# Shorter start-up of the macaron layer: score lead ramp in the first phase, earlier first FFN, split rotary step

A Trainium2 kernel in raw Bass, reviewed for correctness before it was run.

## The reference

~~~python
import numpy as np
import jax
import jax.numpy as jnp
def _softmax(x, axis=-1):
    return jax.nn.softmax(x, axis=axis)
def _gelu(x):
    return jax.nn.gelu(x, approximate=True)
def _silu(x):
    return jax.nn.silu(x)
def _sigmoid(x):
    return jax.nn.sigmoid(x)
def _layernorm(x, axis=-1, eps=1e-05):
    m = jnp.mean(x, axis=axis, keepdims=True)
    v = jnp.var(x, axis=axis, keepdims=True)
    return (x - m) / jnp.sqrt(v + eps)
def _scatter_add(tgt, idx, src, axis=0):
    return tgt.at[idx].add(src)
def _segment_sum(src, seg, n):
    return jax.ops.segment_sum(src, seg, n)
kernel_name = 'mk_macaron_d1_jaxref_r8_245403'
def setup_inputs(seed: int=0):
    np.random.seed(seed)
    _w = jnp.asarray
    def _L0_attn_setup():
        import jax, jax.numpy as jnp
        import numpy as np
        HIDDEN = 128
        N_HEADS = 16
        D_HEAD = HIDDEN // N_HEADS
        def _rope(q, k):
            B, H, N, d = q.shape
            inv_freq = 1.0 / 10000.0 ** (jnp.arange(0, d, 2, dtype=jnp.float32) / d)
            pos = jnp.arange(N, dtype=jnp.float32)
            thetas = pos[:, None] * inv_freq[None, :]
            cos, sin = (jnp.cos(thetas), jnp.sin(thetas))
            def rot(x):
                xp = x.reshape(B, H, N, d // 2, 2)
                xx, xy = (xp[..., 0], xp[..., 1])
                rx = xx * cos - xy * sin
                ry = xx * sin + xy * cos
                return jnp.stack([rx, ry], axis=-1).reshape(B, H, N, d)
            return (rot(q), rot(k))
        key = jax.random.key(seed)
        ks = jax.random.split(key, 9)
        B, N, Hd = (4, 256, HIDDEN)
        s = 1.0 / np.sqrt(Hd)
        return {'x': jax.random.normal(ks[0], (B, N, Hd), jnp.float32), 'Wq': jax.random.normal(ks[1], (Hd, Hd), jnp.float32) * s, 'bq': jax.random.normal(ks[2], (Hd,), jnp.float32) * 0.02, 'Wk': jax.random.normal(ks[3], (Hd, Hd), jnp.float32) * s, 'bk': jax.random.normal(ks[4], (Hd,), jnp.float32) * 0.02, 'Wv': jax.random.normal(ks[5], (Hd, Hd), jnp.float32) * s, 'bv': jax.random.normal(ks[6], (Hd,), jnp.float32) * 0.02, 'Wo': jax.random.normal(ks[7], (Hd, Hd), jnp.float32) * s, 'bo': jax.random.normal(ks[8], (Hd,), jnp.float32) * 0.02}
    _L0_attn_in = _L0_attn_setup()
    def _L0_ffn_setup():
        import jax, jax.numpy as jnp
        import numpy as np
        EPS = 1e-05
        def _quantize(W):
            gamma = jnp.mean(jnp.abs(W))
            return jnp.clip(jnp.round(W / (gamma + EPS)), -1.0, 1.0)
        key = jax.random.key(seed)
        k_x, k_w1, k_b1, k_w2, k_b2 = jax.random.split(key, 5)
        n_embd = 128
        d_ff = 4 * n_embd
        B, S = (4, 512)
        bound1 = 1.0 / np.sqrt(n_embd)
        bound2 = 1.0 / np.sqrt(d_ff)
        x = jax.random.normal(k_x, (B, S, n_embd), dtype=jnp.float32)
        W1 = jax.random.uniform(k_w1, (d_ff, n_embd), jnp.float32, -bound1, bound1)
        b1 = jax.random.uniform(k_b1, (d_ff,), jnp.float32, -bound1, bound1)
        W2 = jax.random.uniform(k_w2, (n_embd, d_ff), jnp.float32, -bound2, bound2)
        b2 = jax.random.uniform(k_b2, (n_embd,), jnp.float32, -bound2, bound2)
        return {'x': x, 'W1': W1, 'b1': b1, 'W2': W2, 'b2': b2}
    _L0_ffn_in = _L0_ffn_setup()
    _d = {'L0_attn_x': _L0_attn_in['x'], 'L0_attn_Wq': _L0_attn_in['Wq'], 'L0_attn_bq': _L0_attn_in['bq'], 'L0_attn_Wk': _L0_attn_in['Wk'], 'L0_attn_bk': _L0_attn_in['bk'], 'L0_attn_Wv': _L0_attn_in['Wv'], 'L0_attn_bv': _L0_attn_in['bv'], 'L0_attn_Wo': _L0_attn_in['Wo'], 'L0_attn_bo': _L0_attn_in['bo'], 'L0_ffn_W1': _L0_ffn_in['W1'], 'L0_ffn_b1': _L0_ffn_in['b1'], 'L0_ffn_W2': _L0_ffn_in['W2'], 'L0_ffn_b2': _L0_ffn_in['b2']}
    _x0 = _d['L0_attn_x']
    _d['L0_attn_x'] = jax.random.normal(jax.random.fold_in(jax.random.key(seed), 1), (8, 512, 128), dtype=_x0.dtype)
    del _x0
    return _d
def reference(L0_attn_x, L0_attn_Wq, L0_attn_bq, L0_attn_Wk, L0_attn_bk, L0_attn_Wv, L0_attn_bv, L0_attn_Wo, L0_attn_bo, L0_ffn_W1, L0_ffn_b1, L0_ffn_W2, L0_ffn_b2):
    def _L0_attn_ref(x, Wq, bq, Wk, bk, Wv, bv, Wo, bo):
        import jax, jax.numpy as jnp
        import numpy as np
        HIDDEN = 128
        N_HEADS = 16
        D_HEAD = HIDDEN // N_HEADS
        def _rope(q, k):
            B, H, N, d = q.shape
            inv_freq = 1.0 / 10000.0 ** (jnp.arange(0, d, 2, dtype=jnp.float32) / d)
            pos = jnp.arange(N, dtype=jnp.float32)
            thetas = pos[:, None] * inv_freq[None, :]
            cos, sin = (jnp.cos(thetas), jnp.sin(thetas))
            def rot(x):
                xp = x.reshape(B, H, N, d // 2, 2)
                xx, xy = (xp[..., 0], xp[..., 1])
                rx = xx * cos - xy * sin
                ry = xx * sin + xy * cos
                return jnp.stack([rx, ry], axis=-1).reshape(B, H, N, d)
            return (rot(q), rot(k))
        B, N, _ = x.shape
        H, d = (N_HEADS, D_HEAD)
        q = (x @ Wq.T + bq).reshape(B, N, H, d).transpose(0, 2, 1, 3)
        k = (x @ Wk.T + bk).reshape(B, N, H, d).transpose(0, 2, 1, 3)
        v = (x @ Wv.T + bv).reshape(B, N, H, d).transpose(0, 2, 1, 3)
        q, k = _rope(q, k)
        scores = jnp.einsum('bhnd,bhmd->bhnm', q, k) / jnp.sqrt(jnp.asarray(d, x.dtype))
        attn = jax.nn.softmax(scores, axis=-1)
        out = jnp.einsum('bhnm,bhmd->bhnd', attn, v)
        out = out.transpose(0, 2, 1, 3).reshape(B, N, H * d)
        return out @ Wo.T + bo
    def _L0_ffn_ref(x, W1, b1, W2, b2):
        import jax, jax.numpy as jnp
        import numpy as np
        EPS = 1e-05
        def _quantize(W):
            gamma = jnp.mean(jnp.abs(W))
            return jnp.clip(jnp.round(W / (gamma + EPS)), -1.0, 1.0)
        Wq1 = _quantize(W1)
        Wq2 = _quantize(W2)
        h = jax.nn.relu(jnp.einsum('bsd,fd->bsf', x, Wq1) + b1)
        out = jnp.einsum('bsf,df->bsd', h, Wq2) + b2
        return out
    x = L0_attn_x
    x = x + 0.5 * _L0_ffn_ref(_layernorm(x, axis=-1), L0_ffn_W1, L0_ffn_b1, L0_ffn_W2, L0_ffn_b2)
    x = x + _L0_attn_ref(_layernorm(x, axis=-1), L0_attn_Wq, L0_attn_bq, L0_attn_Wk, L0_attn_bk, L0_attn_Wv, L0_attn_bv, L0_attn_Wo, L0_attn_bo)
    x = x + 0.5 * _L0_ffn_ref(_layernorm(x, axis=-1), L0_ffn_W1, L0_ffn_b1, L0_ffn_W2, L0_ffn_b2)
    return x
_drawn_inputs = setup_inputs
def setup_inputs(seed=0):
    import zlib
    import numpy as np
    out = dict(_drawn_inputs(seed))
    spreads = {}
    factors = {'L0_attn_Wq': 8.0,
     'L0_attn_bq': 8.0,
     'L0_attn_Wk': 8.0,
     'L0_attn_bk': 8.0,
     'L0_attn_Wv': 7.37,
     'L0_attn_bv': 33.914,
     'L0_attn_Wo': 8.0,
     'L0_attn_bo': 200.0,
     'L0_ffn_b1': 8.0,
     'L0_ffn_b2': 59.625}
    for name, (base, spread) in spreads.items():
        noise = np.random.default_rng([zlib.crc32(name.encode()), seed]).standard_normal(out[name].shape)
        drawn = base * np.exp(spread * noise) if base else spread * noise
        out[name] = jnp.asarray(drawn.astype(out[name].dtype))
    for name, factor in factors.items():
        out[name] = (out[name] * factor).astype(out[name].dtype)
    return out
~~~

## The kernel before

This version passed the check below.

Parts that the change does not touch are left out, as marked.

~~~python
from contextlib import ExitStack
import numpy as np
import concourse.bass as bass
from concourse import mybir
ALU = mybir.AluOpType
ACT = mybir.ActivationFunctionType
AX_X = mybir.AxisListType.X
F32 = mybir.dt.float32
F16 = mybir.dt.float16
BF16 = mybir.dt.bfloat16
P = 128
B, S, D = 8, 512, 128
H = 16
DH = D // H
F = 512
T = S // P
FT = F // P
NST = 2
NSC = 3
QUAD = 4
NQ = H // QUAD
LEAD = 7
PARTS = 3
ROWS = PARTS * PARTS * DH
LN_EPS = 1e-5
Q_EPS = 1e-5
SCALE = float(DH) ** -0.5
STACK_DMAS = 1 + PARTS
STACK_LANDED = 16 * STACK_DMAS
SIDE = {
    (0, 0): ("attn_T", 0, 0), (0, 2): ("heads_T", 0, 1),
    (1, 0): ("k", 0, 0), (1, 2): ("max_T", 0, 1),
    (2, 1): ("ffn1_T", 0, 1), (2, 2): ("q", 0, 0),
    (3, 1): ("ffn1_up", 0, 1), (3, 2): ("ffn1_up", 1, 0),
    (4, 0): ("ffn1_up", 2, 1), (4, 1): ("ffn1_up", 3, 0), (4, 2): ("heads_T", 0, 1),
    (5, 0): ("ffn1_down", 0, 0), (5, 1): ("out_T", 0, 1), (5, 2): ("max_T", 0, 1),
    (6, 0): ("ffn1_down", 1, 0), (6, 1): ("out", 0, 1),
    (7, 0): ("ffn1_down", 2, 0), (7, 1): ("ffn1_down", 3, 0),
    (8, 1): ("ffn2_T", 0, 1),
    (9, 0): ("heads_T", 0, 1), (9, 1): ("ffn2_up", 0, 0), (9, 2): ("max_T", 0, 1),
# ... lines 41 to 47 left out
LN = {(0, 1): ("stats", "ffn1"), (1, 2): ("apply_first", "ffn1"), (2, 0): ("apply_rest", "ffn1"),
    (6, 1): ("stats", "ffn2"), (7, 2): ("apply_first", "ffn2"), (8, 0): ("apply_rest", "ffn2"),
    (11, 0): ("stats", "attn"), (14, 0): ("apply_first", "attn"), (14, 1): ("apply_rest", "attn"),
}
class Phase:
    def __init__(self, i, core=True, next_max=True, ffn1=True, proj=True, post=True):
        self.i, self.core, self.next_max, self.ffn1, self.proj, self.post = i, core, next_max, ffn1, proj, post
    def batch(self, kind):
        return self.i + {"ffn1": 2, "proj": 1, "post": -1}[kind]
    def side(self, step, slot):
        found = SIDE.get((step, slot))
        if found is None:
            return None
        name, arg, bank = found
        if name == "max_T":
            quad = self.i * NQ + (step // QUAD + 1)
            on = self.core and (step < H - QUAD or self.next_max)
            return (name, arg, quad, bank) if on else None
        if name == "heads_T":
            quad = self.i * NQ + step // QUAD - 2
            on = self.post if step < 2 * QUAD else self.core
            return (name, (step // QUAD - 2) % NQ, quad, bank) if on else None
        kind = {"ffn1": "ffn1", "ffn2": "post", "out": "post"}.get(name.split("_")[0], "proj")
        on = {"ffn1": self.ffn1, "proj": self.proj, "post": self.post}[kind]
        return (name, arg, self.batch(kind), bank) if on else None
    def ln(self, step, slot):
        found = LN.get((step, slot))
        if found is None:
            return None
        what, which = found
        kind = {"ffn1": "ffn1", "attn": "ffn1", "ffn2": "post"}[which]
        on = {"ffn1": self.ffn1, "post": self.post}[kind]
        return (what, which, self.batch(kind)) if on else None
    def last_side(self, bank):
        found = [self.side(s, c) for s in range(H) for c in range(3)]
        return [x for x in found if x and x[3] == bank][-1]
def first_ffn(j):
    return ([("ffn1_T", 0, j, 0)] + [("ffn1_up", n, j, 1 - n % 2) for n in range(FT)]
            + [("ffn1_down", n, j, 1) for n in range(T)])
PROLOGUE = (first_ffn(0) + [("attn_T", 0, 0, 0), ("k", 0, 0, 1), ("q", 0, 0, 0), ("v", 0, 0, 1)] + first_ffn(1))
FIRST = dict(post=False)
BEFORE_LAST = dict(ffn1=False)
LAST = dict(next_max=False, ffn1=False, proj=False)
DRAIN = dict(core=False, next_max=False, ffn1=False, proj=False)
LOOP = (1, B - 2)
def wait(engine, semaphore, value):
    if not isinstance(value, int) or value > 0:
        engine.wait_ge(semaphore, value)
def phases(loop):
    yield Phase(0, **FIRST)
# ... lines 98 to 102 left out
def macaron_layer(nc, x, wq, bq, wk, bk, wv, bv, wo, bo, w1, b1, w2, b2, ident, rope_cos, rope_sin, out):
    with ExitStack() as ctx:
        def sb(name, shape, dt=F32):
            return ctx.enter_context(nc.sbuf_tensor(name, shape, dt))
        def psum(name, shape, dt=F32):
            return ctx.enter_context(nc.psum_tensor(name, shape, dt))
        def sem(name):
            return ctx.enter_context(nc.semaphore(name))
# ... lines 111 to 163 left out
        scratch = {n: nc.dram_tensor(f"{n}_scratch", [DH, PARTS, H, S], BF16, kind="Internal").ap() for n in "qk"}
# ... lines 165 to 223 left out
        s_stored = sem("y_stored")
        s_gate = {n: sem(f"gate_{n}") for n in ("sp", "pe", "dve", "pool")}
        def alone(engine, name, semaphore, value):
            if not isinstance(value, int) or value > 0:
                engine.wait_ge(semaphore, value)
                if not isinstance(value, int):
                    engine.sem_inc(s_gate[name])
        CONST_DMAS = 10
        SPLIT_STEPS = 5
        ROPE_STEPS = 7
        def side_read(name, arg, index, bank):
            if name == "max_T":
                return s_maxT, index + 1
            if name == "heads_T":
                return s_attn, index + 1
            if name in ("q", "k"):
                return s_qk[name], index + 1
            if name in ("ffn1_up", "ffn2_up"):
                return s_hid[name[:4]], index * FT + (arg + 1)
            if name in ("ffn1_T", "ffn2_T"):
                return s_lo[name[:4]], index + 1
            return {"attn_T": s_xT, "v": s_v_next, "out_T": s_outT, "out": s_x2,
                    "ffn1_down": s_x1, "ffn2_down": s_y}[name], index + 1
        block = ctx.enter_context(nc.Block())
        def bank_of(n, banks):
            return 1 if n == H * T - 1 and (n + 1) % banks == 1 else n % banks
        def bank_used(n, banks):
            last = n - 1
            while bank_of(last % (H * T), banks) != bank_of(n, banks):
                last -= 1
            return last + 1
        def batch_rows(j):
            return resid[:, bass.ds(j * T, T), :]
        def tile_rows(j, t):
            return resid[:, bass.ds(j * T + t, 1), :].rearrange("p o d -> p (o d)")
        def rotate(engine, gate, n, j):
            done = j * ROPE_STEPS
            engine.wait_ge(s_qk[n], j + 1)
            other, count = ("q", done) if n == "k" else ("k", done + ROPE_STEPS)
            wait(engine, s_rope[other], count)
            engine.tensor_tensor(rope_a[:], qk[n][:], cos_t[:], ALU.mult).then_inc(s_rope[n], 1)
            engine.wait_ge(s_swap[n], (j + 1) * 32)
            engine.tensor_tensor(rope_b[:], qk_swap[n][:], sin_t[:], ALU.mult).then_inc(s_rope[n], 1)
            engine.wait_ge(s_rope[n], done + 2)
            engine.tensor_tensor(rope_a[:], rope_a[:], rope_b[:], ALU.add).then_inc(s_rope[n], 1)
            engine.wait_ge(s_rope[n], done + 3)
            alone(engine, gate, s_scratch[n], j * 16)
            engine.tensor_scalar(qk_parts[n][:, 0, :], rope_a[:], 1.0, 0.0, ALU.mult, ALU.add).then_inc(s_rope[n], 1)
            engine.wait_ge(s_rope[n], done + 4)
            engine.tensor_tensor(rope_b[:], rope_a[:], qk_parts[n][:, 0, :], ALU.subtract).then_inc(s_rope[n], 1)
            alone(engine, gate, s_rope[n], done + 5)
            engine.tensor_scalar(qk_parts[n][:, 1, :], rope_b[:], 1.0, 0.0, ALU.mult, ALU.add).then_inc(s_rope[n], 1)
            engine.wait_ge(s_rope[n], done + 6)
            engine.tensor_tensor(qk_parts[n][:, 2, :], rope_b[:], qk_parts[n][:, 1, :], ALU.subtract).then_inc(s_rope[n], 1)
        @block.sync
        def _(sp):
# ... lines 280 to 297 left out
            def to_scratch(n, j):
                alone(sp, "sp", s_rope[n], (j + 1) * ROPE_STEPS)
                wait(sp, s_stack, j * (NQ * STACK_LANDED))
                sp.dma_start(scratch[n].rearrange("d c h t -> h d c t"), qk_parts[n][:]).then_inc(s_scratch[n], 16)
            def stack(j, g):
# ... lines 303 to 305 left out
                alone(sp, "sp", s_scoresT, j * (H * T) + T * (QUAD * (g + 1) - H))
                wait(sp, s_stack, (j * NQ + g) * STACK_LANDED)
                src = scratch["q"][:, :, hs, :].rearrange("d c h t -> (d c) (h t)")
                src = bass.AP(src.tensor, src.offset, [[0, PARTS]] + [list(y) for y in src.ap])
                sp.dma_start(q_stack[0:ROWS, hs, :].rearrange("p h t -> p (h t)"), src).then_inc(s_stack, 16)
                for a in range(PARTS):
                    src = scratch["k"][:, a, hs, :].rearrange("d h t -> d (h t)")
                    src = bass.AP(src.tensor, src.offset, [list(src.ap[0]), [0, PARTS], list(src.ap[1])])
                    rows_a = slice(a * DH * PARTS, (a + 1) * DH * PARTS)
                    sp.dma_start(k_stack[rows_a, hs, :].rearrange("p h t -> p (h t)"), src).then_inc(s_stack, 16)
            def max_row(i, g):
                alone(sp, "sp", s_maxT, i * NQ + (g + 1))
                wait(sp, s_maxrow, (i * NQ + g) * 16)
                sp.dma_start(q_stack[ROWS:ROWS + PARTS, g * QUAD:(g + 1) * QUAD, :], max_T[:]).then_inc(s_maxrow, 16)
            sp.wait_ge(s_k_fill, 1)
# ... lines 321 to 323 left out
            to_scratch("q", 0)
            for g in range(NQ):
                stack(0, g)
            max_row(0, 0)
            for ph in phases(sp.Fori):
                i = ph.i
                if ph.proj:
                    swap("k", i + 1)
                if ph.core:
                    max_row(i, 1)
                if ph.proj:
                    swap("q", i + 1)
                    to_scratch("k", i + 1)
                    to_scratch("q", i + 1)
                if ph.core:
                    max_row(i, 2)
                if ph.proj:
                    stack(i + 1, 0)
                    stack(i + 1, 1)
                if ph.core:
                    max_row(i, 3)
                if ph.proj:
                    stack(i + 1, 2)
                if ph.next_max:
                    max_row(i + 1, 0)
                if ph.post:
                    alone(sp, "sp", s_y, i)
                    sp.dma_start(out[bass.ds(i - 1, 1)].rearrange("b (p t) d -> p (b t) d", t=T),
                                 batch_rows(i - 1)).then_inc(s_stored, 16)
                if ph.proj:
                    stack(i + 1, 3)
            sp.wait_ge(s_stored, 16 * B)
        @block.tensor
        def _(pe):
            def scores_of(i, s, tiles):
                if s % QUAD == 0 and 0 in tiles:
                    pe.wait_ge(s_stack, (i * NQ + (s // QUAD + 1)) * STACK_LANDED)
                for t in tiles:
                    n = s * T + t
                    wait(pe, s_max, i * (H * T) + bank_used(n, NSC))
                    pe.matmul(scores[:, bank_of(n, NSC), :], q_stack[0:ROWS, s, t * P:(t + 1) * P], k_stack[0:ROWS, s, :],
                              start=True, stop=True).then_inc(s_scores, 1)
            def scores_T_of(i, s, t):
                n = s * T + t
                if s % QUAD == 0 and t == 0:
                    pe.wait_ge(s_maxrow, (i * NQ + (s // QUAD + 1)) * 16)
                wait(pe, s_exp, i * (H * T) + bank_used(n, NST))
                pe.matmul(scores_T[:, bank_of(n, NST), :], k_stack[0:ROWS + PARTS, s, t * P:(t + 1) * P],
                          q_stack[0:ROWS + PARTS, s, :], start=True, stop=True).then_inc(s_scoresT, 1)
            def values(quad, g, kt):
                if kt == 0:
                    pe.wait_ge(s_exp, (quad + 1) * (T * QUAD))
                    pe.wait_ge(s_v_heads, quad + 1)
                    wait(pe, s_heads, quad)
                for j in range(QUAD):
                    mm = pe.matmul(heads_acc[32 * j:32 * j + 32, :], v_heads[:, kt, g * QUAD + j, :],
# ... lines 380 to 382 left out
            last = [None, None]
            def side_work(use):
                if use is None:
                    return
                name, arg, index, b = use
                if last[b] is not None and not (name.endswith("_down") and arg):
                    pe.wait_ge(*side_read(*last[b]))
                last[b] = use
                which = name.split("_")[0]
                if name == "max_T":
                    alone(pe, "pe", s_split, (index + 1) * SPLIT_STEPS)
                    pe.transpose(side[:, b, :].bitcast(BF16)[0:PARTS * QUAD * T, 0:P], max_parts[:].rearrange("p c n -> p (c n)"),
                                 ident_b[:]).then_inc(s_maxT_psum, 1)
                elif name == "heads_T":
                    pe.wait_ge(s_heads, index + 1)
                    for t in range(T):
                        mm = pe.transpose(side[:, b, t * P:(t + 1) * P], heads[:, t * P:(t + 1) * P], ident_f[:])
                    mm.then_inc(s_headsT, 1)
                elif name == "out_T":
                    pe.wait_ge(s_attn, (index + 1) * NQ)
                    for t in range(T):
                        mm = pe.transpose(side[:, b, t * P:(t + 1) * P],
                                          attn_out[:, t, :, :].rearrange("p h d -> p (h d)"), ident_f[:])
                    mm.then_inc(s_outT_psum, 1)
                elif name in ("ffn1_T", "attn_T", "ffn2_T"):
                    pe.wait_ge(s_normed[which], (index + 1) * T)
                    for t in range(T):
# ... lines 410 to 415 left out
                elif name in ("v", "out"):
                    lhs, w = (x_T, 2) if name == "v" else (attn_T, 3)
                    pe.wait_ge(s_xT if name == "v" else s_outT, index + 1)
                    for t in range(T):
                        mm = pe.matmul(side[:, b, t * P:(t + 1) * P], lhs[:, t * P:(t + 1) * P], w_proj[:, w, :],
                                       start=True, stop=True)
                    mm.then_inc(s_v_psum if name == "v" else s_out_psum, 1)
                elif name.endswith("_up"):
                    pe.wait_ge(s_lo[which], index + 1)
                    for n, part in enumerate((x_hi, x_lo)):
                        mm = pe.matmul(side[:, b, :], w1_q[:, arg * P:(arg + 1) * P], part[:], start=(n == 0), stop=(n == 1))
                    mm.then_inc(s_up[which], 1)
                elif name.endswith("_down"):
                    if arg == 0:
                        pe.wait_ge(s_hid[which], (index + 1) * FT)
                    for n in range(FT):
                        mm = pe.matmul(side[:, b, arg * P:(arg + 1) * P], hidden[:, n, arg * P:(arg + 1) * P],
                                       w2_q[:, n, :], start=(n == 0), stop=(n == FT - 1))
                    if arg == T - 1:
                        mm.then_inc(s_down[which], 1)
            pe.wait_ge(s_abs, 2)
            pe.wait_ge(s_ones, 1)
            pe.matmul(side[:, 0, 0:2], ones_f[:], abs_sum[:], start=True, stop=True).then_inc(s_gamma, 1)
            pe.wait_ge(s_thr, 1)
            pe.wait_ge(s_wq, 2)
            pe.wait_ge(s_ident_b, 1)
            pe.wait_ge(s_ident, 16)
            for use in PROLOGUE:
                if use[0] == "k":
                    pe.wait_ge(s_const, 16 * CONST_DMAS)
                side_work(use)
            for s in range(LEAD):
                scores_of(0, s, (0, 1, 2, 3))
                if s == QUAD:
                    side_work(("max_T", 0, 0, 0))
            for ph in phases(pe.Fori):
                i = ph.i
                if not isinstance(i, int) or i > 0:
                    last[:] = [Phase(i - 1, **(LAST if ph.i is B else {})).last_side(b) for b in range(2)]
                for s in range(H):
                    ahead = ph.core and (s < H - LEAD or ph.next_max)
                    ia, sa = (i, s + LEAD) if s < H - LEAD else (i + 1, s + LEAD - H)
                    def scores_pair(t):
                        if ph.core:
                            scores_T_of(i, s, t)
                        if ahead:
                            scores_of(ia, sa, (t,))
                    scores_pair(0)
                    if ph.core:
                        scores_T_of(i, s, 1)
                    side_work(ph.side(s, 0))
                    if ahead:
                        scores_of(ia, sa, (1,))
                    if ph.post if s < QUAD else ph.core:
                        values(i * NQ + (s // QUAD - 1), (s // QUAD - 1) % NQ, s % QUAD)
                    if ahead:
                        scores_of(ia, sa, (2,))
                    if ph.core:
                        scores_T_of(i, s, 2)
                    side_work(ph.side(s, 1))
                    scores_pair(3)
                    side_work(ph.side(s, 2))
        @block.scalar
        def _(act):
            def side_part(use):
                if use is None:
                    return
                name, arg, index, b = use
                which = name.split("_")[0]
                if name == "max_T":
                    act.wait_ge(s_maxT_psum, index + 1)
                    wait(act, s_maxrow, index * 16)
                    act.activation(max_T[:], side[:, b, :].bitcast(BF16)[0:PARTS * QUAD * T, 0:P], ACT.Copy).then_inc(s_maxT, 1)
                elif name == "attn_T":
                    act.wait_ge(s_T["attn"], index + 1)
                    act.activation(x_T[:], side[:, b, :], ACT.Copy).then_inc(s_xT, 1)
                elif name in ("ffn1_T", "ffn2_T"):
                    act.wait_ge(s_T[which], index + 1)
                    act.activation(x_hi[:], side[:, b, :], ACT.Copy).then_inc(s_hi[which], 1)
                elif name in ("q", "k"):
                    act.wait_ge(s_qk_psum[name], index + 1)
                    wait(act, s_rope[name], index * ROPE_STEPS)
                    n = "qk".index(name)
                    act.activation(qk[name][:], side[:, b, :], ACT.Identity, bias=bqk_col[:, n:n + 1]).then_inc(s_qk[name], 1)
# ... lines 500 to 505 left out
            def exps(i, s, t):
                n = s * T + t
                if s % QUAD == 0 and t == 0:
                    wait(act, s_pv, i * NQ + (s // QUAD - 1))
                act.wait_ge(s_scoresT, i * (H * T) + (n + 1))
                act.activation(probs[:, s % (2 * QUAD), t, :], scores_T[:, bank_of(n, NST), :], ACT.Exp,
                               scale=SCALE).then_inc(s_exp, 1)
            def take_heads(quad):
                act.wait_ge(s_pv, quad + 1)
                wait(act, s_headsT, quad)
                act.activation(heads[:], heads_acc[:], ACT.Copy).then_inc(s_heads, 1)
            act.dma_start(w1_raw[:], w1).then_inc(s_w1, 16)
            act.dma_start(w2_raw[:], w2.rearrange("(n p) d -> p n d", p=P)).then_inc(s_w2, 16)
# ... lines 519 to 529 left out
            for ph in phases(act.Fori):
                i = ph.i
                for s in range(H):
                    if s % QUAD == 0 and (ph.post if s < 2 * QUAD else ph.core):
                        take_heads(i * NQ + (s // QUAD - 2))
                    if ph.core:
                        exps(i, s, 0)
                    if ph.core:
                        exps(i, s, 1)
                    side_part(ph.side(s, 0))
                    if ph.core:
                        exps(i, s, 2)
                    side_part(ph.side(s, 1))
                    if ph.core:
                        exps(i, s, 3)
                    side_part(ph.side(s, 2))
        @block.vector
        def _(dve):
            def ln_stats(n, j):
                if n == "ffn1":
                    dve.wait_ge(*((s_x0, 16) if isinstance(j, int) and j == 0 else (s_x, 16 * (B - 1))))
                else:
                    alone(dve, "dve", s_x1 if n == "attn" else s_x2, j + 1)
                for t in range(T):
                    dve.bn_stats(stats[n][:, t, :], tile_rows(j, t)).then_inc(s_stats[n], 1)
                alone(dve, "dve", s_stats[n], (j + 1) * T)
                for t in range(T):
                    dve.bn_aggr(mean_var[n][:, t, :], stats[n][:, t, :]).then_inc(s_var[n], 1)
            def ln_apply(n, j, tiles):
                if 0 in tiles:
                    dve.wait_ge(s_rstd[n], j + 1)
                    dve.wait_ge(s_var[n], (j + 1) * T)
                    wait(dve, s_T[n], j)
                for t in tiles:
                    dve.tensor_scalar(normed[n][:, t, :], tile_rows(j, t), mean_var[n][:, t, 0:1],
                                      rstd[n][:, t:t + 1], ALU.subtract, ALU.mult).then_inc(s_normed[n], 1)
            def norm(use):
                if use is not None:
                    what, n, j = use
                    if what == "stats":
                        ln_stats(n, j)
                    else:
                        ln_apply(n, j, {"apply": range(T), "apply_first": range(T // 2),
                                        "apply_rest": range(T // 2, T)}[what])
            def max_of(i, s, tiles):
                for t in tiles:
                    dve.wait_ge(s_scores, (i * H + s) * T + (t + 1))
                    if s % QUAD == 0 and t == 0:
                        wait(dve, s_split, (i * NQ + s // QUAD) * SPLIT_STEPS)
                    c = (s % QUAD) * T + t
                    dve.tensor_reduce(maxima[:, c:c + 1], scores[:, bank_of(s * T + t, NSC), :], AX_X, ALU.max).then_inc(s_max, 1)
            def split_max(quad):
                n = quad * SPLIT_STEPS
                dve.wait_ge(s_max, (quad + 1) * (QUAD * T))
                wait(dve, s_maxT_psum, quad)
                dve.tensor_copy(max_parts[:, 0, :], maxima[:]).then_inc(s_split, 1)
                dve.wait_ge(s_split, n + 1)
                dve.tensor_tensor(max_rest[:], maxima[:], max_parts[:, 0, :], ALU.subtract).then_inc(s_split, 1)
                dve.wait_ge(s_split, n + 2)
                dve.tensor_copy(max_parts[:, 1, :], max_rest[:]).then_inc(s_split, 1)
                dve.wait_ge(s_split, n + 3)
                dve.tensor_tensor(max_rest2[:], max_rest[:], max_parts[:, 1, :], ALU.subtract).then_inc(s_split, 1)
                dve.wait_ge(s_split, n + 4)
                dve.tensor_copy(max_parts[:, 2, :], max_rest2[:]).then_inc(s_split, 1)
            def side_part(use):
                if use is None:
                    return
                name, arg, index, b = use
                which = name.split("_")[0]
                if name == "heads_T":
                    per_head = side[:, b, :].rearrange("p (t j c) -> p t j c", t=T, j=QUAD)
                    g = arg
                    dve.wait_ge(s_headsT, index + 1)
                    dve.reciprocal(sums_inv[:], per_head[:, :, :, DH]).then_inc(s_inv, 1)
                    dve.wait_ge(s_inv, index + 1)
                    dve.tensor_tensor(attn_out[:, :, g * QUAD:(g + 1) * QUAD, :], per_head[:, :, :, 0:DH],
                                      sums_inv[:].unsqueeze(3).to_broadcast([P, T, QUAD, DH]),
                                      ALU.mult).then_inc(s_attn, 1)
                elif name in ("ffn1_T", "ffn2_T"):
                    dve.wait_ge(s_hi[which], index + 1)
                    dve.tensor_tensor(x_lo[:], side[:, b, :], x_hi[:], ALU.subtract).then_inc(s_lo[which], 1)
                elif name == "v":
                    dve.wait_ge(s_v_psum, index + 1)
                    wait(dve, s_v_heads, index * NQ)
                    dve.tensor_tensor(v_next[:], side[:, b, :].rearrange("p (t d) -> p t d", t=T), rows[:, 0:1, :].to_broadcast([P, T, D]),
                                      ALU.add).then_inc(s_v_next, 1)
                elif name == "out":
                    dve.wait_ge(s_out_psum, index + 1)
                    dve.wait_ge(s_xb["out"], index + 1)
                    dve.tensor_tensor(batch_rows(index), side[:, b, :].rearrange("p (t d) -> p t d", t=T), xb["out"][:], ALU.add).then_inc(s_x2, 1)
                elif name.endswith("_down") and arg == T - 1:
                    dve.wait_ge(s_down[which], index + 1)
                    dve.wait_ge(s_xb[which], index + 1)
                    dve.tensor_tensor(batch_rows(index), side[:, b, :].rearrange("p (t d) -> p t d", t=T), xb[which][:], ALU.add)\
                       .then_inc(s_x1 if which == "ffn1" else s_y, 1)
            dve.memset(ones_f[:], 1.0).then_inc(s_ones, 1)
            dve.memset(minus_half[:], -0.5).then_inc(s_minus_half, 1)
            norm(("stats", "ffn1", 0))
            dve.wait_ge(s_ident, 16)
            dve.tensor_copy(ident_b[:], ident_f[:]).then_inc(s_ident_b, 1)
            dve.wait_ge(s_b2, 16)
            dve.tensor_scalar(b2_half[:], rows[:, 2:3, :], 0.5, None, ALU.mult).then_inc(s_b2h, 1)
            norm(("apply", "ffn1", 0))
            dve.wait_ge(s_gamma, 1)
            dve.tensor_scalar(thr[:, 0, :], side[:, 0, 0:2], 1.0 / (F * D), Q_EPS, ALU.mult, ALU.add).then_inc(s_thr, 1)
            dve.wait_ge(s_thr, 1)
            dve.tensor_scalar(thr[:, 1, :], thr[:, 0, :], 0.5, None, ALU.mult).then_inc(s_thr, 1)
            dve.tensor_scalar(thr[:, 2, :], thr[:, 0, :], -0.5, None, ALU.mult).then_inc(s_thr, 1)
            dve.wait_ge(s_thr, 3)
            dve.tensor_scalar(is_low[:], w1_raw[:], thr[:, 2, 0:1], None, ALU.is_lt).then_inc(s_thr, 1)
            dve.wait_ge(s_thr, 4)
            dve.scalar_tensor_tensor(out=w1_q[:], in0=w1_raw[:], scalar=thr[:, 1, 0:1], in1=is_low[:],
                                     op0=ALU.is_gt, op1=ALU.subtract).then_inc(s_wq, 1)
            dve.wait_ge(s_wq, 1)
            w2_flat = w2_raw[:].rearrange("p n d -> p (n d)")
            dve.tensor_scalar(is_low[:], w2_flat, thr[:, 2, 1:2], 0.5, ALU.is_lt, ALU.mult).then_inc(s_thr, 1)
            dve.tensor_scalar(is_high[:], w2_flat, thr[:, 1, 1:2], 0.5, ALU.is_gt, ALU.mult).then_inc(s_thr, 1)
            dve.wait_ge(s_thr, 6)
            dve.tensor_tensor(w2_q[:].rearrange("p n d -> p (n d)"), is_high[:], is_low[:], ALU.subtract).then_inc(s_wq, 1)
            for use in PROLOGUE:
                if use[0] == "v":
                    dve.wait_ge(s_const, 16 * CONST_DMAS)
                    rotate(dve, "dve", "k", 0)
                side_part(use)
                if use == ("ffn1_T", 0, 1, 0):
                    rotate(dve, "dve", "q", 0)
                if use[0] == "ffn1_down" and use[1] == T - 1:
                    norm(("stats", "attn", use[2]))
                    norm(("apply", "attn", use[2]))
                    if use[2] == 0:
                        norm(("stats", "ffn1", 1))
                        norm(("apply", "ffn1", 1))
            for s in range(LEAD):
                max_of(0, s, (0, 1, 2, 3))
                if s == QUAD - 1:
                    split_max(0)
            for ph in phases(dve.Fori):
                i = ph.i
                for s in range(H):
                    ahead = ph.core and (s < H - LEAD or ph.next_max)
                    ia, sa = (i, s + LEAD) if s < H - LEAD else (i + 1, s + LEAD - H)
                    if ahead:
                        max_of(ia, sa, (0,))
                    side_part(ph.side(s, 0))
                    norm(ph.ln(s, 0))
                    if ahead:
                        max_of(ia, sa, (1, 2))
                    side_part(ph.side(s, 1))
                    norm(ph.ln(s, 1))
                    if ahead:
                        max_of(ia, sa, (3,))
                        if sa % QUAD == QUAD - 1:
                            split_max(ia * NQ + sa // QUAD)
                    side_part(ph.side(s, 2))
                    norm(ph.ln(s, 2))
        @block.gpsimd
        def _(pool):
            def inv_std(n, j):
                pool.wait_ge(s_var[n], (j + 1) * T)
                alone(pool, "pool", s_normed[n], j * T)
                pool.tensor_scalar(var_eps[n][:], mean_var[n][:, :, 1], LN_EPS, None, ALU.add).then_inc(s_vareps[n], 1)
                pool.wait_ge(s_vareps[n], j + 1)
                pool.tensor_tensor(rstd[n][:], var_eps[n][:], minus_half[:], ALU.pow).then_inc(s_rstd[n], 1)
            def add_bias(n, j):
                ready, used, bias = {"ffn1": (None, s_x1, b2_half[:]), "out": (s_x1, s_x2, rows[:, 1:2, :]),
                                     "ffn2": (s_x2, s_y, b2_half[:])}[n]
                if ready is None:
                    pool.wait_ge(*((s_x0, 16) if isinstance(j, int) and j == 0 else (s_x, 16 * (B - 1))))
                else:
                    pool.wait_ge(ready, j + 1)
                alone(pool, "pool", used, j)
                pool.tensor_tensor(xb[n][:], batch_rows(j), bias.to_broadcast([P, T, D]), ALU.add).then_inc(s_xb[n], 1)
            def fill_values(j, g):
                pool.wait_ge(s_v_next, j + 1)
                alone(pool, "pool", s_pv, j * NQ + (g + 1 - NQ))
                pool.tensor_scalar(v_heads[:, :, g * QUAD:(g + 1) * QUAD, 0:DH],
                                   v_next[:].rearrange("p t (h c) -> p t h c", h=H)[:, :, g * QUAD:(g + 1) * QUAD, :],
                                   1.0, 0.0, ALU.mult, ALU.add).then_inc(s_v_heads, 1)
            pool.wait_ge(s_minus_half, 1)
            inv_std("ffn1", 0)
            pool.wait_ge(s_b2h, 1)
            add_bias("ffn1", 0)
            pool.memset(k_stack[:], -1.0).then_inc(s_k_fill, 1)
            pool.memset(v_heads[:], 0.0).then_inc(s_v_fill, 1)
            pool.wait_ge(s_v_fill, 1)
            pool.memset(v_heads[:, :, :, DH], 1.0).then_inc(s_v_fill, 1)
            inv_std("attn", 0)
            inv_std("ffn1", 1)
            add_bias("ffn1", 1)
            pool.wait_ge(s_v_fill, 2)
            fill_values(0, 0)
            fill_values(0, 1)
            inv_std("attn", 1)
            for ph in phases(pool.Fori):
                i = ph.i
                if ph.core:
                    fill_values(i, 2)
                if ph.post:
                    add_bias("out", i - 1)
                if ph.ffn1:
                    inv_std("ffn1", i + 2)
                if ph.proj:
                    rotate(pool, "pool", "k", i + 1)
                if ph.core:
                    fill_values(i, 3)
                if ph.proj:
                    rotate(pool, "pool", "q", i + 1)
                if ph.ffn1:
                    add_bias("ffn1", i + 2)
                if ph.post:
                    inv_std("ffn2", i - 1)
                    add_bias("ffn2", i - 1)
                if ph.ffn1:
                    inv_std("attn", i + 2)
                if ph.proj:
                    fill_values(i + 1, 0)
                    fill_values(i + 1, 1)
def kernel(**inputs):
    import concourse.bacc as bacc
    from concourse.bass_utils import run_bass_kernel_spmd
    def given(name, transpose=False):
        a = np.asarray(inputs[name])
        return np.ascontiguousarray(a.T if transpose else a)
    position = (np.arange(P)[None, :] * T + np.arange(T)[:, None]).reshape(-1).astype(np.float32)
    channel = np.arange(D) % DH
# ... lines 755 to 769 left out
    args = [nc.dram_tensor(f"in_{n}", a.shape, mybir.dt.from_np(a.dtype), kind="ExternalInput").ap()
            for n, a in arrays.items()]
    out = nc.dram_tensor("out_y", (B, S, D), F32, kind="ExternalOutput").ap()
# ... lines 773 to 776 left out
~~~

## The change

The change shortens the serial part before the steady-state loop. Five heads of row maxima, not seven, are computed before the first phase, and that phase catches up by taking two heads in each of its first two steps, as listed by `Phase.ahead`. The first FFN begins before both weight matrices are quantised, since TensorE now waits for each matrix only where it is first used. The rotary step is split so that the value projection can be taken off PSUM while the swap DMAs are in flight, and the second batch's attention normalisation moves behind the first head's maxima.

~~~diff
--- before.py
+++ after.py
@@ -19,8 +19,9 @@
 NSC = 3
 QUAD = 4
 NQ = H // QUAD
 LEAD = 7
+START = 5
 PARTS = 3
 ROWS = PARTS * PARTS * DH
 LN_EPS = 1e-5
 Q_EPS = 1e-5
@@ -77,8 +78,18 @@
         what, which = found
         kind = {"ffn1": "ffn1", "attn": "ffn1", "ffn2": "post"}[which]
         on = {"ffn1": self.ffn1, "post": self.post}[kind]
         return (what, which, self.batch(kind)) if on else None
+    def ahead(self, step):
+        if not self.core or (step >= H - LEAD and not self.next_max):
+            return [], [], [], []
+        if isinstance(self.i, int) and self.i == 0 and step < LEAD - START:
+            heads = (START + 2 * step, START + 2 * step + 1)
+        else:
+            heads = (step + LEAD,)
+        tiles = [(self.i + h // H, h % H, t) for h in heads for t in range(T)]
+        part = len(tiles) // 4
+        return [tiles[n * part:(n + 1) * part] for n in range(4)]
     def last_side(self, bank):
         found = [self.side(s, c) for s in range(H) for c in range(3)]
         return [x for x in found if x and x[3] == bank][-1]
 def first_ffn(j):
@@ -255,14 +266,16 @@
         def batch_rows(j):
             return resid[:, bass.ds(j * T, T), :]
         def tile_rows(j, t):
             return resid[:, bass.ds(j * T + t, 1), :].rearrange("p o d -> p (o d)")
-        def rotate(engine, gate, n, j):
+        def rotate_begin(engine, n, j):
             done = j * ROPE_STEPS
             engine.wait_ge(s_qk[n], j + 1)
             other, count = ("q", done) if n == "k" else ("k", done + ROPE_STEPS)
             wait(engine, s_rope[other], count)
             engine.tensor_tensor(rope_a[:], qk[n][:], cos_t[:], ALU.mult).then_inc(s_rope[n], 1)
+        def rotate_end(engine, gate, n, j):
+            done = j * ROPE_STEPS
             engine.wait_ge(s_swap[n], (j + 1) * 32)
             engine.tensor_tensor(rope_b[:], qk_swap[n][:], sin_t[:], ALU.mult).then_inc(s_rope[n], 1)
             engine.wait_ge(s_rope[n], done + 2)
             engine.tensor_tensor(rope_a[:], rope_a[:], rope_b[:], ALU.add).then_inc(s_rope[n], 1)
@@ -354,12 +367,12 @@
                     stack(i + 1, 3)
             sp.wait_ge(s_stored, 16 * B)
         @block.tensor
         def _(pe):
-            def scores_of(i, s, tiles):
-                if s % QUAD == 0 and 0 in tiles:
-                    pe.wait_ge(s_stack, (i * NQ + (s // QUAD + 1)) * STACK_LANDED)
-                for t in tiles:
+            def scores_of(tiles):
+                for i, s, t in tiles:
+                    if s % QUAD == 0 and t == 0:
+                        pe.wait_ge(s_stack, (i * NQ + (s // QUAD + 1)) * STACK_LANDED)
                     n = s * T + t
                     wait(pe, s_max, i * (H * T) + bank_used(n, NSC))
                     pe.matmul(scores[:, bank_of(n, NSC), :], q_stack[0:ROWS, s, t * P:(t + 1) * P], k_stack[0:ROWS, s, :],
                               start=True, stop=True).then_inc(s_scores, 1)
@@ -436,45 +449,44 @@
             pe.wait_ge(s_abs, 2)
             pe.wait_ge(s_ones, 1)
             pe.matmul(side[:, 0, 0:2], ones_f[:], abs_sum[:], start=True, stop=True).then_inc(s_gamma, 1)
             pe.wait_ge(s_thr, 1)
-            pe.wait_ge(s_wq, 2)
-            pe.wait_ge(s_ident_b, 1)
             pe.wait_ge(s_ident, 16)
             for use in PROLOGUE:
+                if use[:3] == ("ffn1_up", 0, 0):
+                    pe.wait_ge(s_wq, 1)
+                if use[:3] == ("ffn1_down", 0, 0):
+                    pe.wait_ge(s_wq, 2)
                 if use[0] == "k":
                     pe.wait_ge(s_const, 16 * CONST_DMAS)
                 side_work(use)
-            for s in range(LEAD):
-                scores_of(0, s, (0, 1, 2, 3))
+            for s in range(START):
+                scores_of([(0, s, t) for t in range(T)])
                 if s == QUAD:
+                    pe.wait_ge(s_ident_b, 1)
                     side_work(("max_T", 0, 0, 0))
             for ph in phases(pe.Fori):
                 i = ph.i
                 if not isinstance(i, int) or i > 0:
                     last[:] = [Phase(i - 1, **(LAST if ph.i is B else {})).last_side(b) for b in range(2)]
                 for s in range(H):
-                    ahead = ph.core and (s < H - LEAD or ph.next_max)
-                    ia, sa = (i, s + LEAD) if s < H - LEAD else (i + 1, s + LEAD - H)
-                    def scores_pair(t):
-                        if ph.core:
-                            scores_T_of(i, s, t)
-                        if ahead:
-                            scores_of(ia, sa, (t,))
-                    scores_pair(0)
+                    ahead = ph.ahead(s)
+                    if ph.core:
+                        scores_T_of(i, s, 0)
+                    scores_of(ahead[0])
                     if ph.core:
                         scores_T_of(i, s, 1)
                     side_work(ph.side(s, 0))
-                    if ahead:
-                        scores_of(ia, sa, (1,))
+                    scores_of(ahead[1])
                     if ph.post if s < QUAD else ph.core:
                         values(i * NQ + (s // QUAD - 1), (s // QUAD - 1) % NQ, s % QUAD)
-                    if ahead:
-                        scores_of(ia, sa, (2,))
+                    scores_of(ahead[2])
                     if ph.core:
                         scores_T_of(i, s, 2)
                     side_work(ph.side(s, 1))
-                    scores_pair(3)
+                    if ph.core:
+                        scores_T_of(i, s, 3)
+                    scores_of(ahead[3])
                     side_work(ph.side(s, 2))
         @block.scalar
         def _(act):
             def side_part(use):
@@ -570,15 +582,8 @@
                         ln_stats(n, j)
                     else:
                         ln_apply(n, j, {"apply": range(T), "apply_first": range(T // 2),
                                         "apply_rest": range(T // 2, T)}[what])
-            def max_of(i, s, tiles):
-                for t in tiles:
-                    dve.wait_ge(s_scores, (i * H + s) * T + (t + 1))
-                    if s % QUAD == 0 and t == 0:
-                        wait(dve, s_split, (i * NQ + s // QUAD) * SPLIT_STEPS)
-                    c = (s % QUAD) * T + t
-                    dve.tensor_reduce(maxima[:, c:c + 1], scores[:, bank_of(s * T + t, NSC), :], AX_X, ALU.max).then_inc(s_max, 1)
             def split_max(quad):
                 n = quad * SPLIT_STEPS
                 dve.wait_ge(s_max, (quad + 1) * (QUAD * T))
                 wait(dve, s_maxT_psum, quad)
@@ -590,8 +595,18 @@
                 dve.wait_ge(s_split, n + 3)
                 dve.tensor_tensor(max_rest2[:], max_rest[:], max_parts[:, 1, :], ALU.subtract).then_inc(s_split, 1)
                 dve.wait_ge(s_split, n + 4)
                 dve.tensor_copy(max_parts[:, 2, :], max_rest2[:]).then_inc(s_split, 1)
+            def max_of(tiles):
+                for i, s, t in tiles:
+                    dve.wait_ge(s_scores, (i * H + s) * T + (t + 1))
+                    if s % QUAD == 0 and t == 0:
+                        wait(dve, s_split, (i * NQ + s // QUAD) * SPLIT_STEPS)
+                    c = (s % QUAD) * T + t
+                    dve.tensor_reduce(maxima[:, c:c + 1], scores[:, bank_of(s * T + t, NSC), :], AX_X, ALU.max)\
+                       .then_inc(s_max, 1)
+                    if c == QUAD * T - 1:
+                        split_max(i * NQ + s // QUAD)
             def side_part(use):
                 if use is None:
                     return
                 name, arg, index, b = use
@@ -639,48 +654,47 @@
             dve.tensor_scalar(is_low[:], w1_raw[:], thr[:, 2, 0:1], None, ALU.is_lt).then_inc(s_thr, 1)
             dve.wait_ge(s_thr, 4)
             dve.scalar_tensor_tensor(out=w1_q[:], in0=w1_raw[:], scalar=thr[:, 1, 0:1], in1=is_low[:],
                                      op0=ALU.is_gt, op1=ALU.subtract).then_inc(s_wq, 1)
+            side_part(PROLOGUE[0])
             dve.wait_ge(s_wq, 1)
             w2_flat = w2_raw[:].rearrange("p n d -> p (n d)")
             dve.tensor_scalar(is_low[:], w2_flat, thr[:, 2, 1:2], 0.5, ALU.is_lt, ALU.mult).then_inc(s_thr, 1)
             dve.tensor_scalar(is_high[:], w2_flat, thr[:, 1, 1:2], 0.5, ALU.is_gt, ALU.mult).then_inc(s_thr, 1)
             dve.wait_ge(s_thr, 6)
             dve.tensor_tensor(w2_q[:].rearrange("p n d -> p (n d)"), is_high[:], is_low[:], ALU.subtract).then_inc(s_wq, 1)
-            for use in PROLOGUE:
+            for use in PROLOGUE[1:]:
                 if use[0] == "v":
                     dve.wait_ge(s_const, 16 * CONST_DMAS)
-                    rotate(dve, "dve", "k", 0)
+                    rotate_begin(dve, "k", 0)
                 side_part(use)
-                if use == ("ffn1_T", 0, 1, 0):
-                    rotate(dve, "dve", "q", 0)
+                if use[0] == "v":
+                    rotate_end(dve, "dve", "k", 0)
+                if use[:3] == ("ffn1_T", 0, 1):
+                    rotate_begin(dve, "q", 0)
+                    rotate_end(dve, "dve", "q", 0)
                 if use[0] == "ffn1_down" and use[1] == T - 1:
                     norm(("stats", "attn", use[2]))
-                    norm(("apply", "attn", use[2]))
                     if use[2] == 0:
+                        norm(("apply", "attn", 0))
                         norm(("stats", "ffn1", 1))
                         norm(("apply", "ffn1", 1))
-            for s in range(LEAD):
-                max_of(0, s, (0, 1, 2, 3))
-                if s == QUAD - 1:
-                    split_max(0)
+            for s in range(START):
+                max_of([(0, s, t) for t in range(T)])
+                if s == 0:
+                    norm(("apply", "attn", 1))
             for ph in phases(dve.Fori):
                 i = ph.i
                 for s in range(H):
-                    ahead = ph.core and (s < H - LEAD or ph.next_max)
-                    ia, sa = (i, s + LEAD) if s < H - LEAD else (i + 1, s + LEAD - H)
-                    if ahead:
-                        max_of(ia, sa, (0,))
+                    ahead = ph.ahead(s)
+                    max_of(ahead[0])
                     side_part(ph.side(s, 0))
                     norm(ph.ln(s, 0))
-                    if ahead:
-                        max_of(ia, sa, (1, 2))
+                    max_of(ahead[1])
+                    max_of(ahead[2])
                     side_part(ph.side(s, 1))
                     norm(ph.ln(s, 1))
-                    if ahead:
-                        max_of(ia, sa, (3,))
-                        if sa % QUAD == QUAD - 1:
-                            split_max(ia * NQ + sa // QUAD)
+                    max_of(ahead[3])
                     side_part(ph.side(s, 2))
                     norm(ph.ln(s, 2))
         @block.gpsimd
         def _(pool):
@@ -728,13 +742,15 @@
                     add_bias("out", i - 1)
                 if ph.ffn1:
                     inv_std("ffn1", i + 2)
                 if ph.proj:
-                    rotate(pool, "pool", "k", i + 1)
+                    rotate_begin(pool, "k", i + 1)
+                    rotate_end(pool, "pool", "k", i + 1)
                 if ph.core:
                     fill_values(i, 3)
                 if ph.proj:
-                    rotate(pool, "pool", "q", i + 1)
+                    rotate_begin(pool, "q", i + 1)
+                    rotate_end(pool, "pool", "q", i + 1)
                 if ph.ffn1:
                     add_bias("ffn1", i + 2)
                 if ph.post:
                     inv_std("ffn2", i - 1)
~~~

## The check

The check is the build for the chip, then a run in the instruction-level simulator with its race detector on. The run must end, and the outputs must be finite and agree with the reference within bounds. The ways it can end:

A. it passes
B. a data race: two accesses to the same memory (SBUF, PSUM or DRAM) that nothing orders, a PSUM bank conflict among them
C. a semaphore race: a wait that different increments can meet, or an increment or clear that is not ordered with a wait and can change what the wait sees
D. deadlock or hang: instructions wait on each other for ever, whether the build finds the cycle, the simulator stops, or the run times out
E. NaN or inf turns up in an output or on the way
F. wrong values: finite, but they differ from the reference by more than the check allows
G. a read of memory that was never written or still holds another tile's data, or an access out of bounds
H. the build refuses the kernel: no space, an operand or instruction that the hardware rules do not allow, or a check of the builder such as low-precision accumulation
I. the chip stops the program with an error

## The review, before the run

**Steady state.** For non-ramp steps, `ahead` gives one head cut into four single tiles. The TensorE order is still T0, S0, T1, side, S1, values, S2, T2, side, T3, S3, side. VectorE still takes tile 0, then 1 and 2, then 3, and splits after tile 3. GpSimd calls `rotate_begin` and `rotate_end` back to back. The loop body therefore issues the old stream; only `self.i + 0` is new as an expression.

**Ramp.** The prologue covers heads 0–4, step 0 takes 5 and 6, step 1 takes 7 and 8, and step 2 takes 9 = 2 + LEAD. No head is skipped or repeated. Tiles keep the order n = 0…63, so `s_scores`, `s_max` and the three score banks count as before. In steps 0 and 1 TensorE waits for `s_max` ≥ n − 2 at tile n, and VectorE reduces in the same order.

**Split and max_T.**
- `split_max(0)` runs after c == 15 of head 3, before head 4 waits for `s_split` ≥ 5. TensorE issues max_T 0 after head 4; s == QUAD is still reached because START is 5.
- `split_max(1)` now runs in step 1 after n = 31, inside `ahead[1]`. It needs `s_maxT_psum` ≥ 1, which the prologue supplied. Head 8 then waits for `s_split` ≥ 10 on the same engine.
- max_T 1 sits at (1, 2), after TensorE has issued n = 28…35, so its wait for 10 can be met. Its bank 1 was last read by ffn1_down of batch 1 (`s_x1` ≥ 2).

**Cycles in steps 0 and 1.** In step 0 VectorE waits between maxima only for input DMAs and for its own increments. At (1, 2) it waits for GpSimd's `inv_std("ffn1", 2)`, which precedes the GpSimd rotary work. ScalarE's attn_T and k parts follow TensorE work that needs earlier maxima and the moved `apply attn 1`. No cycle was found.

**Moved `apply attn 1`.** It waits for `s_rstd` ≥ 2, `s_var` ≥ 8 and `s_T` ≥ 1. GpSimd reaches `inv_std("attn", 1)` after `fill_values(0, 0)` and `fill_values(0, 1)`, whose `s_pv` thresholds are negative. The consumer is attn_T at (0, 0) in phase 0, which waits for `s_normed` ≥ 8. VectorE gets there after head 0, and TensorE does not block on it before heads 1–4 are issued.

**Early FFN.** Bank 0 holds gamma first; `pe.wait_ge(s_thr, 1)` orders its read before the transposes. ffn1_T then needs `s_normed`, ScalarE fills `x_hi`, and VectorE's `side_part(PROLOGUE[0])` follows `s_hi`. `w1_q` is guarded by `s_wq` ≥ 1 at ffn1_up 0, and `w2_q` by `s_wq` ≥ 2 at ffn1_down 0. `is_low` is rewritten only after VectorE's own `s_wq` ≥ 1. The x_hi/x_lo path points to `ident_f` for these transposes; `ident_b` is awaited before max_T.

**Rotary split.** `rope_a` of k is live across VectorE's v part, which writes only `v_next`. The v matmul needs `s_qk["k"]`, not the rotation. q still waits for `s_rope["k"]` ≥ 7, which protects both shared buffers.

**WAR on the stacks.** `stack(1, g)` waits for 16(g+1) transposed scores. Each head's plain scores still precede its transposed ones on TensorE, and max rows lie on partitions disjoint from the score rows.

**Numerics.** The operations and operand values are unchanged.

**Least trusted place.** It is the early FFN, because ScalarE's prologue and the buffer declarations are not shown. If `is_low` or `is_high` shared memory with `hidden` or `x_lo`, the removed early wait for `s_wq` ≥ 2 would matter. If ScalarE waited for `w2_q` before `x_hi`, VectorE would hang. Nothing shown suggests either.

A 91%, B 3%, C 1%, D 3%, E 0.5%, F 0.5%, G 0.5%, H 0.4%, I 0.1%

Forecast: A

## The result

The version passed the check.

## Why

The check passed, so the run ended without a reported race and its outputs agreed. The lines below explain that. None of the slips named was run.

**Ramp count.** `START` heads 0–4 are done before the first phase. Step 0 takes heads 5 and 6, step 1 takes 7 and 8, and step 2 takes 2 + `LEAD` = 9. Each head comes once and in order, so the linear wait `(i * H + s) * T + (t + 1)` on `s_scores` and the bank reuse through `bank_used(n, NSC)` still hold. The ramp needs an integer `i` of 0, which `phases` supplies with `yield Phase(0, **FIRST)`. With `START = 4` the test `if s == QUAD` would never be true, max_T 0 would never be issued, and TensorE would wait for `s_maxrow` for ever.

**Split inside the ramp.** In step 1, `ahead[1]` ends with head 7, tile 3, which is n = 31, and `ahead[2]` begins with head 8. Head 8 waits for `s_split` ≥ 10. The call `split_max(i * NQ + s // QUAD)` now stands in `max_of` right after `c == QUAD * T - 1`, so the five increments precede that wait on VectorE. Had the split stayed at the end of the step, after `ahead[3]`, VectorE would have reached the wait first. It would then have waited for its own later instructions.

**First FFN.** One of two edits depends on the other. On VectorE, `side_part(PROLOGUE[0])` waits for `s_hi`, and the second `s_wq` increment comes after it. On TensorE, `pe.wait_ge(s_wq, 2)` formerly stood before the first transpose and now stands before the first ffn1_down. Had it stayed, TensorE would have waited there for that second increment, while VectorE waited earlier in its own code for the transpose behind TensorE's wait. That is a cycle.

The moved waits still guard the weights: `s_wq` ≥ 1 comes before ffn1_up reads `w1_q`, and `s_wq` ≥ 2 before ffn1_down reads `w2_q`. Since `s_lo` now precedes the write of `w2_q` on VectorE, it could not replace the second wait.

**Side bank 0.** VectorE's read of the gamma sums is ordered before the first transposes by `pe.wait_ge(s_thr, 1)`. Iterating over `PROLOGUE[1:]` keeps `s_lo` at one increment per batch. With the whole list, `x_lo` would be made twice and every later wait on the first FFN's `s_lo` would be one count early.

**Rotary buffers.** `rope_a` of k is live across the v part, which writes `v_next`. `rotate_begin` of q still waits for `s_rope["k"]` ≥ 7. Placed before `rotate_end` of k, it would wait on VectorE for increments later in VectorE's code.

**Moved normalisation.** `norm(("apply", "attn", 1))` follows head 0's maxima. Its reader, attn_T in step 0, waits for `s_normed` ≥ 8. TensorE issues heads 1–4 first, and VectorE needs nothing behind attn_T to get through the normalisation.

**Not settled.** ScalarE's prologue and the buffer declarations are in lines left out above. The pass fits the view that ScalarE needs no `w2_q` before `x_hi` and that `is_low` and `is_high` share no memory with the FFN buffers, but no printed line states either. No time was measured, so whether the start-up became shorter is open.

## On a chip

No run on a chip is shown, so the gain in time is open. VectorE instructions with two SBUF inputs can block GpSimd instructions that read SBUF (the Trainium skill, SBUF page), and the prologue now interleaves these engines differently. The simulator's race detector reported no unordered access, but only a run on a chip would test the order under its real timing.

## The review in hindsight

The forecast was right. What decided it was counting the ramp out: heads 5 to 8 in two steps, head 9 next, and then following `s_split` to 10 "inside `ahead[1]`", ahead of head 8's wait on the same engine. The walk through waits in steps 0 and 1 looked for cross-engine cycles in the same way and found none.

One real gap lies in the early FFN. The review checked that `w1_q` and `w2_q` are guarded, and noted that VectorE would hang if ScalarE waited for `w2_q`. It did not say that the removal of TensorE's early `pe.wait_ge(s_wq, 2)` is what keeps the moved `side_part(PROLOGUE[0])` from closing a cycle. It named the removed wait only as a possible lost guard against shared memory. The order of the two `s_wq` increments around `side_part` on VectorE shows the coupling.

The remark that these transposes use `ident_f` was an inference. Another argument was at hand: on VectorE the copy into `ident_b` precedes the first FFN normalisation, whose `s_normed` the transposes await. It rests on program order on VectorE, not on a wait for `s_ident_b`.

## What to carry to other kernels

When a start-up ramp takes more work per step than the steady state, count the items through to the first ordinary step. Check that every bookkeeping step fires at its item, not at the end of the step, because a group may now end in the middle. When work moves ahead of a later producer on one engine, look for the other engine's coarse wait on that producer: if the moved work needs something behind that wait, the wait must be split or moved, and each consumer still needs a wait that covers what it reads.
